# A change to a kernel

A Trainium2 kernel in raw Bass. Each change is traced through the code before it is run; then its result is given, and at the end why.

## The inputs

The reference program's inputs, by name, type and shape:

~~~text
x: float32 [8, 512, 512]
ctx_1024: float32 [8, 77, 512]
L0_xattn_Wq: float32 [512, 512]
L0_xattn_bq: float32 [512]
L0_xattn_Wk: float32 [512, 512]
L0_xattn_bk: float32 [512]
L0_xattn_Wv: float32 [512, 512]
L0_xattn_bv: float32 [512]
L0_xattn_Wo: float32 [512, 512]
L0_xattn_bo: float32 [512]
L0_ffn_ln1_weight: float32 [512]
L0_ffn_ln1_bias: float32 [512]
L0_ffn_ln2_weight: float32 [512]
L0_ffn_ln2_bias: float32 [512]
L0_ffn_qkv_weight: float32 [768, 512]
L0_ffn_proj_weight: float32 [512, 512]
L0_ffn_router_weight: float32 [512, 8]
L0_ffn_moe_w1: float32 [8, 512, 1024]
L0_ffn_moe_w2: float32 [8, 1024, 512]
~~~

## The kernel

This version passes the check below. Parts that the changes do not touch are left out, as marked.

~~~python
from contextlib import ExitStack
import concourse.bass as bass
from concourse import mybir
F32 = mybir.dt.float32
F32R = mybir.dt.float32r
I32 = mybir.dt.int32
F16 = mybir.dt.float16
ALU = mybir.AluOpType
ACT = mybir.ActivationFunctionType
X = mybir.AxisListType.X
P = 128
S = 8
L = 512
D = 512
KT = D // P
H = 16
DH = D // H
SK = 77
NKV = 4
# ... lines 20 to 22 left out
NT = S * NC
N = S * L
E = 8
# ... lines 26 to 29 left out
NBLK = E * BPE
GB = 2
GPE = BPE // GB
# ... lines 33 to 36 left out
TB = 32
FX = 7
# ... lines 39 to 66 left out
def need(engine, sem, value):
    if not isinstance(value, int) or value > 0:
        engine.wait_ge(sem, value)
def need_apart(engine, *waits):
    waits = [(sem, v if isinstance(v, int) else engine.to_reg(v)) for sem, v in waits]
    if not all(isinstance(v, int) for _, v in waits):
# ... lines 73 to 77 left out
def build(nc, a, out):
    x2d = a["x"].rearrange("b l d -> (b l) d")
# ... lines 80 to 83 left out
    with whole:
# ... lines 85 to 109 left out
        with main:
            build_main(nc, a, x2d, mid, out2d, z2d, small, logits, tops, choice, rows, weights, groups, keeper(main), sem)
# ... lines 112 to 114 left out
LP = 4
FF = LP + 10
STEPS = NT + FF + 6
EARLY_LOW = FF + 1
KEY_BANKS = (6, 7, 0, 1, 2, 3, 4, 5)
# ... lines 120 to 128 stand in the diff
    return i - lag if 0 <= i - lag < NT else None
# ... lines 130 to 142 stand in the diff
    return [job for job in jobs if job[1] is not None]
def own_bank(kind, t, j):
    if kind == "q":
# ... lines 146 to 152 stand in the diff
def psum_plan():
    place, ousted, user, turn = {}, {}, [None] * 8, [0, 3]
    def take(job, banks):
        place[job] = banks[0]
# ... lines 157 to 159 left out
    for n in range(8):
        take(("key", n, 0), [KEY_BANKS[n]])
# ... lines 162 to 165 left out
        for kind, t, j, half in psum_jobs(i):
# ... lines 167 to 174 left out
def build_main(nc, a, x2d, mid, out2d, z2d, small, logits, tops, choice, row_table, weights, groups, sb, sem):
    ident, ln1w, ln1b, ln2w, ln2b, bq, bk, mask, blocks, tmask = (
        small[n] for n in ("ident", "ln1w", "ln1b", "ln2w", "ln2b", "bq", "bk", "mask", "blocks", "tmask"))
    wr = small["wr"].rearrange("p (k e) -> p k e", e=E)
    wq = [sb("wq_hi", [P, KT, D], F32R), sb("wq_lo", [P, KT, D], F32R)]
    wo = [sb("wo_hi", [P, KT, D], F32R), sb("wo_lo", [P, KT, D], F32R)]
    kT = sb("kT", [P, KT, S * SK])
    va = sb("va", [SK, S, H, DH])
    bo = sb("bo", [P, D])
    xa = sb("xa", [P, 3, D])
    xc = sb("xc", [P, 2, D])
    xT = [sb("xT_hi", [P, KT, 2 * P], F32R), sb("xT_lo", [P, KT, 2 * P], F32R)]
    qT = sb("qT", [P, KT, 2 * P])
    pr = sb("pr", [P, 2, 4, 4, SK])
    pT = sb("pT", [SK, 4, 4, P])
# ... lines 190 to 195 stand in the diff
    expo = sb("expo", [P, 2])
    fx = sb("fx", [P, FX, D])
# ... lines 198 to 200 left out
    shared_space = sb("ctx_then_block", [P, KT * S * SK + KT * D])
# ... lines 202 to 211 left out
    cT = part(0, [KT, S * SK])
    rv = part(KT * S * SK, [KT, D])
# ... lines 214 to 216 left out
    hq, kbd = part(3072, [NKV, P]), part(3584, [NKV, 4, TB])
    vn = part(4096, [2, P])
    vbd = sb("vbd", [P, NKV, 4, DH])
    stage = fx[:, FX - 1, :]
    bv = vbd[:, :, :, :].rearrange("p g j d -> p (g j d)")
    rk = h1[:, :, 0:D]
    rpj = h1[:, :, 0:D]
    rq = fx[:, 0:4, :]
    rqkv = fx[:, 0:6, :].rearrange("p a d -> p (a d)").rearrange("p (k n) -> p k n", k=KT)
# ... lines 226 to 238 left out
    with main_psum:
        ps = main_psum.enter_context(nc.psum_tensor("main_ps", [P, 8, 512], F32))
        small_in, wv_in, wq_in, wo_in, qkv_in, pj_in, bias_in, tok_in = (
            sem(n) for n in ("small_in", "wv_in", "wq_in", "wo_in", "qkv_in", "pj_in", "bias_in", "tok_in"))
        keys_in = [sem(f"keys_in{k}") for k in range(KT)]
        xa_in = [sem(f"xa_in{n}") for n in range(3)]
        xc_in = [sem(f"xc_in{n}") for n in range(2)]
        fx_in = [sem(f"fx_in{n}") for n in range(FX)]
# ... lines 247 to 253 stand in the diff
                 "o2_mm ao_done a_hi a_lo pj_mm h0_done h1_done stat_h rstd_h z2_done base_done z2t_mm y2_done "
                 "lg_mm lg_evac cleared dve_link pool_link "
# ... lines 256 to 258 left out
        va_in = [sem(f"va_in{b}") for b in range(VB)]
        place, ousted = psum_plan()
        read_out = {
# ... lines 262 to 265 left out
            "s": lambda t, j: (s["shifted"], 2 * t + 2),
            "pv": lambda t, j: (s["o_lo"], t + 1), "z2t": lambda t, j: (s["y2_done"], 4 * t + 4),
            "pj": lambda t, j: (s["h1_done"], t + 1), "p2t": lambda t, j: (s["p2t_evac"], t + 1),
            "qkv": lambda t, j: (s["k_turned" if j else "q_turned"], t + 1),
            "lg": lambda t, j: (s["lg_evac"], t + 1), "wo": lambda t, j: (s["x2_done"], t + 1),
        }
        def bank(kind, t, j=0):
# ... lines 273 to 279 stand in the diff
            first = (f // 8) * P + (f % 8) * 16 + 4 * j
            return dram.rearrange("(s l) d -> s l d", l=L)[:, first:first + 4, :]
# ... lines 282 to 285 left out
        def split_matmuls(pe, dst, lhs, rhs):
            for k in range(KT):
                for n, (l, r) in enumerate(PASSES):
                    last = pe.matmul(dst, lhs(l, k), rhs(r, k), start=k == 0 and n == 0,
                                     stop=k == KT - 1 and n == 2)
            return last
        def parts(ap):
            return ap.rearrange("p (k n) -> p k n", k=KT)
        def value_rows(b):
            found = []
            for seq in range(S):
                first, end = max(seq * SK, P * b), min((seq + 1) * SK, P * (b + 1))
                if first < end:
                    found.append((seq, first - P * b, first - seq * SK, end - first))
            return found
        def weight_piece(i):
            n = i - 3
# ... lines 303 to 310 stand in the diff
        def _(sp):
            def load_x(t):
                need(sp, s["xt_mm"], t - 2)
                sp.dma_start(xa[:, t % 3, :], x2d[row0(t):row0(t) + P, :]).then_inc(xa_in[t % 3], 16)
            for k in range(KT):
                sp.dma_start(cT[:, k, :], a["ctx_columns"][:, k, :]).then_inc(keys_in[k], 16)
                sp.dma_start(rk[:, k, :], a["wk_rows"][:, k, :]).then_inc(keys_in[k], 16)
# ... lines 318 to 323 left out
            sp.dma_start(rv, a["wv_rows"]).then_inc(wv_in, 16)
            sp.dma_start(ro, a["wo_rows"]).then_inc(wo_in, 16)
            sp.wait_ge(s["wq_lo"], 1)
            sp.dma_start(rqkv, a["qkv_rows"]).then_inc(qkv_in, 16)
            sp.wait_ge(s["key_mm"], 8)
            sp.dma_start(rpj, a["proj_rows"]).then_inc(pj_in, 16)
# ... lines 330 to 345 stand in the diff
                    for j in range(4):
                        sp.dma_start(block_rows(z2d, f, j), h1[TB * j:TB * (j + 1), f % 4, :])\
# ... lines 348 to 355 left out
                if t is not None:
                    sp.wait_ge(s["x2_done"], t + 1)
                    sp.dma_start(mid[row0(t):row0(t) + P, :], x2[:, t % 2, :]).then_inc(x2_out[t % 2], 16)
# ... lines 359 to 381 left out
        def _(pool):
# ... lines 383 to 410 left out
            for i in range(STEPS):
# ... lines 412 to 428 left out
                if i == 2:
                    pool.wait_ge(s["wo_hi"], 1)
                    pool.tensor_tensor(wo[1][:, :, :], ro, wo[0][:, :, :].bitcast(F32), ALU.subtract)\
                        .then_inc(s["wo_lo"], 1)
                f = tile(i, FF)
                if f is not None:
                    pool.wait_ge(s["z_hi"], f + 1)
                    need(pool, s["qkv_mm"], 2 * (f - 1))
# ... lines 437 to 443 stand in the diff
                    shape = [P, NKV, 4, DH]
                    pool.tensor_tensor(vbd[:, :, :, :],
                                       bc(vn[:, f % 2, :].rearrange("p (g d) -> p g d", g=NKV), 2, shape),
                                       blocks.unsqueeze(1).unsqueeze(3).to_broadcast(shape), ALU.mult)\
                        .then_inc(s["v_spread"], 1)
                t = tile(i, LP)
                if t is not None:
                    pool.wait_ge(bias_in, 32)
                    pool.wait_ge(xc_in[t % 2], 16 * (t // 2 + 1))
                    pool.tensor_tensor(xc[:, t % 2, :], xc[:, t % 2, :], bo[:, :], ALU.add).then_inc(s["bias_x"], 1)
# ... lines 454 to 483 left out
                if piece is not None:
                    n, raw, halves, _ = piece
                    pool.wait_ge(s["piece_hi"], n + 1)
                    pool.tensor_tensor(halves[1], raw, halves[0].bitcast(F32), ALU.subtract).then_inc(s["piece_lo"], 1)
                if i == 11:
                    pool.wait_ge(s["val_mm"], VB)
                    pool.memset(kbd, 0.0).then_inc(s["cleared"], 1)
                if i == LATE:
                    pool.wait_ge(s["x2_done"], NT)
                    pool.memset(groups["xg"][:, :, :, :], 0.0).then_inc(s["xg_cleared"], 1)
                for j in FIRST_PIECES.get(i - 1, ()):
                    if j < 6:
                        weights["low"](pool, 0, 0, j)
            pool.wait_ge(s["xg_cleared"], 1)
        @block.scalar
        def _(act):
            def norm_x(t):
# ... lines 501 to 506 stand in the diff
            act.activation(wq[0][:, :, :], rq, ACT.Copy).then_inc(s["wq_hi"], 1)
            def exponentials(i):
                t = tile(i, 2)
                if t is not None:
                    for half in range(2):
# ... lines 512 to 517 stand in the diff
                    act.wait_ge(s["pv_mm"], t + 1)
                    need(act, s["wo_mm"], t)
                    act.activation(oT[0][:, :, :], parts(bank("pv", t)), ACT.Copy).then_inc(s["o_hi"], 1)
            act.dma_start(x2[0:TB, 0, 0:P], a["token_sel"]).then_inc(tok_in, 16)
            act.dma_start(x2[0:TB, 1, :], a["token_mask"]).then_inc(tok_in, 16)
# ... lines 523 to 534 stand in the diff
                    act.activation(token_mask[:, :], x2[0:TB, 1, :], ACT.Copy).then_inc(s["tok_done"], 1)
                    act.wait_ge(wo_in, 16)
                    act.activation(wo[0][:, :, :], ro, ACT.Copy).then_inc(s["wo_hi"], 1)
                t = tile(i, LP)
                if t is not None:
                    for j in range(4):
                        act.wait_ge(s["pt_mm"], 4 * t + j + 1)
                        need(act, s["pv_mm"], t)
# ... lines 543 to 548 stand in the diff
                if f is not None:
                    act.wait_ge(s["p2t_mm"], f + 1)
                    need(act, s["o2_mm"], f)
                    act.activation(p2T, parts(bank("p2t", f)), ACT.Copy).then_inc(s["p2t_evac"], 1)
                if i % 2 == 0 and tile(i, 2) is not None:
                    t = tile(i, 2)
                    act.wait_ge(small_in, 16)
                    for m in range(KT):
                        if m % 2 == 0:
                            act.wait_ge(s["q_mm"], t + m // 2 + 1)
# ... lines 559 to 562 left out
                if f is not None:
# ... lines 564 to 566 left out
                    for k in range(KT):
                        act.activation(y[:, k, :], bank("zt", f)[:, k * P:(k + 1) * P], ACT.Identity,
                                       bias=ln1b[:, k:k + 1], scale=ln1w[:, k:k + 1]).then_inc(s["y_done"], 1)
                    act.wait_ge(s["y_done"], 4 * f + 4)
                    need(act, s["qkv_mm"], 2 * (f - 1))
                    act.activation(zT[f % 2][0][:, :, :], y, ACT.Copy).then_inc(s["z_hi"], 1)
# ... lines 573 to 576 left out
                if f is not None:
# ... lines 578 to 580 left out
                    need(act, s["piece_lo"], 8)
                    act.activation(h1[:, f % 4, 0:D], fx[:, f % FX, :], ACT.Identity, bias=shift[:, f % 8:f % 8 + 1],
                                   scale=rf[:, f % 8, 1:2]).then_inc(s["h0_done"], 1)
                f = tile(i, FF + 2)
# ... lines 585 to 590 stand in the diff
                    need(act, s["pj_mm"], f)
                    act.activation(aT[0][:, :, :], parts(ao), ACT.Copy).then_inc(s["a_hi"], 1)
# ... lines 593 to 597 left out
                if f is not None:
                    act.wait_ge(s["lg_mm"], f + 1)
                    act.activation(logits[:, f, :], bank("lg", f)[:, 0:E], ACT.Copy).then_inc(s["lg_evac"], 1)
                f = tile(i, FF + 1)
                if f is not None:
                    act.wait_ge(s["qkv_mm"], 2 * f + 2)
                    need(act, s["v_spread"], f - 1)
                    act.activation(vn[:, f % 2, :], bank("qkv", f, 1)[:, P:2 * P], ACT.Copy).then_inc(s["v_kept"], 1)
                t = tile(i, 0)
                if t is not None and i >= FF + 2:
                    norm_x(t)
                f = tile(i, FF + 4)
                if f is not None:
                    act.wait_ge(s["z2t_mm"], f + 1)
                    need(act, s["lg_mm"], f)
                    for k in range(KT):
                        act.activation(y2[:, k, :], bank("z2t", f)[:, k * P:(k + 1) * P], ACT.Identity,
                                       bias=ln2b[:, k:k + 1], scale=ln2w[:, k:k + 1]).then_inc(s["y2_done"], 1)
# ... lines 616 to 636 left out
        def _(dve):
# ... lines 638 to 643 left out
            def stats_x(t):
                dve.wait_ge(xa_in[t % 3], 16 * (t // 3 + 1))
                need(dve, s["stat_x"], t)
                need(dve, s["rstd_x"], t - 1)
                stats(xa[:, t % 3, :], bnx, mvx[:, t % 2, :]).then_inc(s["stat_x"], 1)
# ... lines 649 to 651 left out
            def choose(a, b, third):
                shape = [P, b - a, E]
                ranked = bc(ranks, 1, shape)
                some = equal[:, 0:b - a, :]
                left = rest[:, a:b, :]
                def at_top(k, src):
                    return dve.tensor_tensor(some, src, tops[:, a:b, k:k + 1].to_broadcast(shape), ALU.is_equal)
                def lowest(k):
                    chained(dve.tensor_tensor(some, some, ranked, ALU.mult))
                    chained(dve.tensor_reduce(first[:, k, a:b], some, X, ALU.max))
                def mark(k):
                    return dve.tensor_tensor(hot[:, k, a:b, :], bc(first[:, k, a:b], 2, shape), ranked, ALU.is_equal)
                if third in (0, None):
                    dve.wait_ge(s["consts_done"], 1)
                    chained(at_top(0, logits[:, a:b, :]))
                    lowest(0)
                if third in (1, None):
                    chained(mark(0))
                    chained(dve.scalar_tensor_tensor(left, hot[:, 0, a:b, :], HUGE, logits[:, a:b, :], ALU.mult, ALU.add))
                    chained(at_top(1, left))
                if third in (2, None):
                    lowest(1)
                    chained(mark(1))
                    dve.tensor_tensor(choice["both"][:, a:b, :], hot[:, 0, a:b, :], hot[:, 1, a:b, :], ALU.add)\
                       .then_inc(s["counted"], 1)
# ... lines 677 to 685 left out
                dve.tensor_tensor(choice["both"][:, t, :], hot[:, 0, t, :], hot[:, 1, t, :], ALU.add)\
# ... lines 687 to 719 left out
            def write_rows():
                table = ps[:, place["table", 0, 0], 0:NBLK]
                empty, negative, token = (choice[c] for c in ("empty", "negative", "token"))
                dve.wait_ge(s["tabled"], 2 * NT // BATCH)
                dve.tensor_scalar(negative, table, 0.0, N / 2.0 - 1, ALU.is_lt, ALU.add)
                chained(dve.tensor_scalar(empty, table, 0.0, 2.0 * N - (N / 2.0 - 1), ALU.is_equal, ALU.mult))
# ... lines 726 to 733 stand in the diff
            def take_keys(first, end):
                for n in range(first, end):
                    m, h = divmod(n, 2)
                    dve.wait_ge(s["key_mm"], n + 1)
                    dve.tensor_scalar(kT[:, m, h * HC:(h + 1) * HC], bank("key", n)[:, 0:HC], bk[:, m:m + 1], None,
                                      ALU.add).then_inc(s["key_done"], 1)
            def low_attended(i):
                t = tile(i, LP + 1)
                if t is not None:
                    dve.wait_ge(s["o_hi"], t + 1)
                    dve.tensor_tensor(oT[1][:, :, :], parts(bank("pv", t)), oT[0][:, :, :].bitcast(F32),
                                      ALU.subtract).then_inc(s["o_lo"], 1)
# ... lines 746 to 750 left out
                    dve.tensor_tensor(xT[1][:, :, half], parts(bank("xt", t)), xT[0][:, :, half].bitcast(F32),
                                      ALU.subtract).then_inc(s["xt_lo"], 1)
            take_keys(0, 6)
            def norm_z(i):
                f = tile(i, FF - 1)
                if f is not None:
                    dve.wait_ge(s["rstd_f"], f + 1)
                    dve.wait_ge(s["val_mm"], VB)
                    need(dve, s["zt_mm"], f)
                    dve.tensor_scalar(z, fx[:, f % FX, :], mvf[:, f % 2, 0:1], rf[:, f % 8, 0:1],
                                      ALU.subtract, ALU.mult).then_inc(s["z_done"], 1)
# ... lines 762 to 767 left out
            for i in range(STEPS):
                if i == 2:
                    take_keys(6, 8)
                if i == 0 or i > EARLY_LOW + 1:
# ... lines 772 to 782 stand in the diff
                    dve.wait_ge(s["pj_mm"], f + 1)
                    dve.tensor_tensor(h1[:, f % 4, 0:D], bank("pj", f), h1[:, f % 4, 0:D], ALU.add)\
# ... lines 785 to 788 left out
                if t is not None and i > EARLY_LOW:
                    stats_x(t)
                t = tile(i, LP + 1)
                if t is not None:
                    dve.wait_ge(s["wo_mm"], t + 1)
                    dve.wait_ge(s["bias_x"], t + 1)
                    dve.wait_ge(s["tok_done"], 1)
                    need(dve, x2_out[t % 2], 16 * (t // 2))
                    dve.tensor_tensor(x2[:, t % 2, :], bank("wo", t), xc[:, t % 2, :], ALU.add)\
                       .then_inc(s["x2_done"], 1)
# ... lines 799 to 801 left out
                if f is not None:
                    dve.wait_ge(s["s2_mm"], f + 1)
                    scores = bank("s2", f).rearrange("p (b k) -> p b k", b=16)
                    need(dve, s["p2t_mm"], f)
                    if i <= LATE:
# ... lines 807 to 809 left out
                f = tile(i, FF + 3)
                if f is not None:
# ... lines 812 to 819 stand in the diff
                        dve.wait_ge(va_in[b - 1], 16 * len(value_rows(b - 1)))
                    n = min(P, S * SK - P * b)
                    dve.tensor_tensor(stage[0:n, :], bank("val", b)[0:n, :], bv[0:n, :], ALU.add)\
                       .then_inc(s["val_done"], 1)
                t = tile(i, 2)
                if t is not None:
                    dve.wait_ge(s["s_mm"], t + 1)
                    dve.wait_ge(s["wo_lo"], 1)
# ... lines 828 to 834 left out
                if f is not None:
                    dve.wait_ge(s["a_hi"], f + 1)
                    dve.tensor_tensor(aT[1][:, :, :], parts(ao), aT[0][:, :, :].bitcast(F32),
                                      ALU.subtract).then_inc(s["a_lo"], 1)
                if t is not None:
                    need(dve, s["pt_mm"], 4 * (t - 1))
                    for half in range(2):
                        if i <= FF and half == (0 if t < S else 1):
                            sooner(i + 1)
                        dve.tensor_tensor(pr[:, t % 2, 2 * half:2 * half + 2, :, :],
                                          scores[:, 2 * half:2 * half + 2, :, :],
                                          bc(nm[:, 8 * half:8 * half + 8].rearrange("p (b g) -> p b g", b=2), 3,
                                             [P, 2, 4, SK]), ALU.add).then_inc(s["shifted"], 1)
                f = tile(i, FF + 4)
                if f is not None:
                    dve.wait_ge(s["rstd_h"], f + 1)
# ... lines 851 to 856 stand in the diff
                    need(dve, s["shared2"], f - 1)
                    chained(dve.tensor_reduce(den2[:, :], p2, X, ALU.add))
# ... lines 859 to 868 stand in the diff
                        k_turn = dve.transpose(kbd[rows, :, j, :],
                                               bank("qkv", f, 1)[rows, 0:P].rearrange("p (g d) -> p g d", g=NKV))
                    k_turn.then_inc(s["k_turned"], 1)
# ... lines 872 to 875 left out
                if f is not None:
                    dve.wait_ge(s["lg_evac"], f + 1)
                    chained(dve.max(tops[:, f, :], logits[:, f, :]))
                    need(dve, s["gap_exp"], f - 1)
# ... lines 880 to 885 stand in the diff
                    later(i + 1)
                t = tile(i, -1)
                if t is not None and 0 < i <= EARLY_LOW:
                    stats_x(t)
# ... lines 890 to 907 left out
        def _(pe):
            def transposes(kind, t, src):
                bank_free(pe, kind, t)
                for k in range(KT):
                    last = pe.transpose(bank(kind, t)[:, k * P:(k + 1) * P], src[:, k * P:(k + 1) * P], ident)
                return last
# ... lines 914 to 919 stand in the diff
                if a == 0:
                    bank_free(pe, "place", 0)
                pe.wait_ge(s["counted"], batches)
                for f in range(a, b):
# ... lines 924 to 926 left out
                        pe.matmul(places[:, f + 1:NT, :], same_seq, bc(both, 1, [P, NT - 1 - f, E]), start=False,
                                  stop=False)
# ... lines 929 to 945 stand in the diff
                if tp is not None:
                    for b in range(4):
                        pe.wait_ge(s["shared"], 2 * tp + b // 2 + 1)
                        bank_free(pe, "pt", tp, b)
                        for g in range(4):
                            last = pe.transpose(bank("pt", tp, b)[0:SK, g * P:(g + 1) * P], pr[:, tp % 2, b, g, :],
                                                ident)
                        last.then_inc(s["pt_mm"], 1)
# ... lines 954 to 959 stand in the diff
                    for j in range(2):
                        bank_free(pe, "q", tq, j)
                        for m in range(2):
                            cols = slice((2 * j + m) * P, (2 * j + m + 1) * P)
                            last = split_matmuls(pe, bank("q", tq, j)[:, m * 256:(m + 1) * 256],
                                                 lambda h, k: wq[h][:, k, cols], lambda h, k: xT[h][:, k, :])
                        last.then_inc(s["q_mm"], 1)
# ... lines 967 to 975 left out
                if fs is not None:
# ... lines 977 to 982 left out
                    for g in range(NKV):
                        last = pe.matmul(bank("s2", fs)[:, g * P:(g + 1) * P], hq[:, g, :],
                                         kbd[:, g, :, :].rearrange("p j k -> p (j k)"),
                                         start=i <= LATE, stop=i <= LATE or g == NKV - 1)
                    last.then_inc(s["s2_mm"], 1)
                if fo is not None:
                    pe.wait_ge(s["p2t_evac"], fo + 1)
                    pe.wait_ge(s["v_spread"], fo + 1)
                    bank_free(pe, "o2", fo)
                    for g in range(NKV):
                        last = pe.matmul(bank("o2", fo)[:, g * P:(g + 1) * P], p2T[:, g, :],
                                         vbd[:, g, :, :].rearrange("p j d -> p (j d)"), start=True, stop=True)
# ... lines 995 to 1009 stand in the diff
                    bank_free(pe, "s", tq)
                    for g in range(4):
                        for b in range(4):
                            rows = slice(b * DH, (b + 1) * DH)
                            last = pe.matmul(ps[:, b, g * SK:(g + 1) * SK],
                                             qT[rows, g, (tq % 2) * P:(tq % 2 + 1) * P],
                                             kT[rows, g, (tq % S) * SK:(tq % S + 1) * SK], start=True, stop=True)
                    last.then_inc(s["s_mm"], 1)
                if fq is not None:
                    pe.wait_ge(s["piece_lo"], 8)
# ... lines 1020 to 1023 left out
                for k in range(KT):
                    if fq is not None:
                        for n, (l, r) in enumerate(PASSES):
                            last = pe.matmul(bank("qkv", fq, 0), zT[fq % 2][l][:, k, :], wqkv[r][:, k, 0:D],
# ... lines 1028 to 1030 left out
                    if fr is not None:
                        pe.wait_ge(s["y2_done"], 4 * fr + k + 1)
                        last = pe.matmul(bank("lg", fr)[:, 0:E], y2[:, k, :], wr[:, k, :], start=k == 0,
# ... lines 1034 to 1043 left out
                if tp is not None:
# ... lines 1045 to 1049 left out
                    for g in range(4):
                        for b in range(4):
                            last = pe.matmul(bank("pv", tp)[b * DH:(b + 1) * DH, g * P:(g + 1) * P],
# ... lines 1053 to 1062 left out
            for b in range(2 * NT // BATCH):
                pe.wait_ge(s["hots"], b + 1)
                for n in range(BATCH):
                    last = pe.matmul(ps[:, place["table", 0, 0], 0:NBLK], choice["hot_row"][:, b % 2, :, n],
# ... lines 1067 to 1083 left out
CH = 8
PER = 2 * GPE
TURN = (2, 3, 1, 4, 0)
def table_col(g, b):
    e, turn = divmod(g.s, GPE)
    at = At(g.c, g.off - turn + TURN[turn], PER)
    return at.count(GB, b)
def expert_weights(a, sb, sem):
# ... lines 1092 to 1100 left out
    def weights_free(engine, c, p, j):
        if isinstance(c, int) and c == 0:
            return
        last = At(c, GPE * p - GPE - 1, PER)
# ... lines 1105 to 1125 left out
    def low(pool, c, p, j):
        n = At(c, CH * p + j, 2 * CH)
        pool.wait_ge(s["w_hi"], n.count(1, 1))
        weights_free(pool, c, p, j)
        pool.tensor_tensor(weight_piece(p, 1, j), raw[:, j % 2, :],
                           weight_piece(p, 0, j).bitcast(F32), ALU.subtract).then_inc(s["w_lo"], 1)
    return {"w1": w1, "w2": w2, "load": load, "high": high, "low": low, "counts": s}
def build_experts(nc, out2d, z2d, small, rows_table, weights, groups, sb, sem):
    ident, ln2w, ln2b = small["ident"], small["ln2w"], small["ln2b"]
    w1, w2, load, high, low = (weights[n] for n in ("w1", "w2", "load", "high", "low"))
# ... lines 1136 to 1139 left out
    xT = [[sb(f"gT_{p}{h}", [P, KT, GB * P], F32R) for h in range(2)] for p in range(2)]
# ... lines 1141 to 1143 left out
    W = GB * P
    with ExitStack() as st:
        pT = st.enter_context(nc.psum_tensor("gather_ps", [P, GB, 512], F32))
        pH = st.enter_context(nc.psum_tensor("hidden_ps", [P, 4, 512], F32))
        pY = st.enter_context(nc.psum_tensor("expert_ps", [P, GB, 512], F32))
# ... lines 1149 to 1167 left out
        def _(sp):
# ... lines 1169 to 1174 left out
        def weights_free(engine, c, p, j):
            if isinstance(c, int) and c == 0:
                return
            last = At(c, GPE * p - GPE - 1, PER)
# ... lines 1179 to 1182 left out
        def split_pieces(c, i):
# ... lines 1184 to 1186 left out
            at = (0, 2, 4, 6, 7, 8)
            return [(c, p, j) for j in range(at[g], at[g + 1])]
        @block.gpsimd
        def _(pool):
# ... lines 1191 to 1195 left out
            def step(c, i):
# ... lines 1197 to 1211 left out
                if g.within(NG):
                    need(pool, scattered[GB - 1], g.count(16))
                    for k in range(GB):
                        need_apart(pool, (s["summed"], g.count(GB, k + 1)))
# ... lines 1216 to 1221 stand in the diff
            for k in range(GB):
                pool.wait_ge(scattered[k], 16 * NG)
        @block.scalar
        def _(act):
# ... lines 1226 to 1245 left out
        def _(dve):
# ... lines 1247 to 1283 left out
        def _(pe):
            def turn_rows(c, i):
                g = At(c, i - 4, PER)
                if g.within(NG):
                    need(pe, s["yk_done"], g.count(KT))
                    for k in range(GB):
                        pe.wait_ge(gathered[g.s % 2][k], g.turns(2, 16, 16))
                        for m in range(KT):
                            last = pe.transpose(pT[:, k, m * P:(m + 1) * P], xg[:, g.s % 2, k, m * P:(m + 1) * P],
# ... lines 1293 to 1296 left out
            def step(c, i):
                g = At(c, i - 6, PER)
                if g.within(NG):
# ... lines 1300 to 1304 left out
                    with pe.If(row < N):
                        for q in range(4):
                            need(pe, s["gelu"], g.count(4, q - 3))
                            for f in range(2):
                                cols = slice((2 * q + f) * P, (2 * q + f + 1) * P)
                                for k in range(KT):
                                    if q == 0 and f == 0:
                                        pe.wait_ge(s["xt_lo"], g.count(KT, k + 1))
                                    for n, (l, r) in enumerate(PASSES):
                                        last = pe.matmul(pH[:, q, f * W:(f + 1) * W], w1[p][l][:, k, cols],
# ... lines 1315 to 1328 left out
                if g.within(NG):
# ... lines 1330 to 1335 left out
                    with pe.If(row < N):
                        for k in range(GB):
                            need(pe, s["summed"], g.count(GB, k - 1))
                            for f in range(FT):
                                for n, (l, r) in enumerate(PASSES):
                                    last = pe.matmul(pY[:, k, :], hT[par][l][:, f, k * P:(k + 1) * P],
# ... lines 1342 to 1352 left out
def constants(np):
# ... lines 1354 to 1357 left out
    place = block * 4 + pos
# ... lines 1359 to 1403 left out
~~~

## The check

Each version is built for the chip and then run in the instruction-level simulator with its race detector on. The run must end, and the outputs must be finite and agree with the reference within bounds. A version can fail by a data race, a semaphore race, a deadlock, NaN or inf, wrong values, a read of memory that it has not written, or a refusal by the build. The simulator fills memory that was never written with NaN and refuses most reads of bytes that still belong to an earlier tile.

## Change 1, to the kernel above

~~~diff
--- before.py
+++ after.py
@@ -120,9 +120,11 @@
 LATE = NT + LP + 2
 FIRST_PIECES = {LATE: (0,), LATE + 2: (1,), LATE + 4: (2,), LATE + 6: (3,), LATE + 7: (4,), LATE + 8: (5,),
                 LATE + 9: (6,), LATE + 10: (7,)}
-LATE_LOW = {LATE + 11: 6, LATE + 12: 7}
+LATE_LOW = {LATE + 11: 6}
 VB = -(-S * SK // P)
-CHOICES = {STEPS - 7: (0, 26, 0), STEPS - 6: (0, 26, 1), STEPS - 5: (0, 26, 2), STEPS - 2: (26, 31, None)}
+VALUES = {2: ((0, 0), (1, 2)), 3: ((2, 2),), 4: ((3, -1), (4, 2))}
+VALUE_BANKS = (4, 5, 4, 6, 5)
+CHOICES = {STEPS - 7: (0, 26, 0), STEPS - 6: (0, 26, 1), STEPS - 5: (0, 26, 2), STEPS - 3: (26, 31, None)}
 COUNTS = {STEPS - 4: (0, 9, 1), STEPS - 3: (9, 18, 1), STEPS - 2: (18, 26, 1), STEPS - 1: (26, 31, 2)}
 PASSES = ((0, 0), (0, 1), (1, 0))
 def tile(i, lag):
@@ -130,13 +132,15 @@
 def psum_jobs(i):
     tx, tq, tp, tw = tile(i, 1), tile(i, 2), tile(i, LP), tile(i, LP + 1)
     fz, fq, fs, fo, ft, fr = (tile(i, FF + n) for n in range(6))
-    jobs = [("xt", tx, 0, 1)] + [("pt", tp, j, 0) for j in range(4)] + [("p2t", fo, 0, 0)]
+    def values(stage):
+        return [("val", b, 0, 1) for b, at in VALUES.get(i, ()) if at == stage]
+    jobs = values(-1) + [("xt", tx, 0, 1)] + [("pt", tp, j, 0) for j in range(4)] + [("p2t", fo, 0, 0)]
+    jobs += values(0)
     if i % 2 == 0:
         jobs += [("q", tq, 0, 0), ("q", tq, 1, 0)]
     jobs += [("wo", tw, 0, 1), ("zt", fz, 0, 0)] if i == FF + 1 else [("zt", fz, 0, 0), ("wo", tw, 0, 1)]
     jobs += [("s2", fs, 0, 1), ("o2", fo, 0, 1)]
-    if 0 <= i - 2 < VB:
-        jobs += [("val", i - 2, 0, 1)]
+    jobs += values(2)
     jobs += [("s", tq, 0, 0), ("qkv", fq, 0, 1),
              ("lg", fr, 0, 1), ("qkv", fq, 1, 1)]
     jobs += [("z2t", ft, 0, 1), ("pv", tp, 0, 1), ("pj", fo, 0, 1)]
@@ -146,7 +150,9 @@
         return j
     if kind == "zt":
         return 2
-    if kind in ("pt", "val"):
+    if kind == "val":
+        return VALUE_BANKS[t]
+    if kind == "pt":
         return 4 + j % 2
     odd = {"xt": t, "pv": t + LP - 1, "wo": t + LP + 1}[kind] % 2
     return 6 + odd
@@ -190,6 +196,7 @@
     oT = [sb("oT_hi", [P, KT, P], F32R), sb("oT_lo", [P, KT, P], F32R)]
     x2 = sb("x2", [P, 2, D])
     wqkv = [sb("wqkv_hi", [P, KT, QKV], F32R), sb("wqkv_lo", [P, KT, QKV], F32R)]
+    cTh = [w[:, :, 0:S * SK] for w in wqkv]
     wpj = [sb("wpj_hi", [P, KT, D], F32R), sb("wpj_lo", [P, KT, D], F32R)]
     token_sel = sb("token_sel", [TB, P], F32R)
     token_mask = sb("token_mask", [TB, 16 * TB], F32R)
@@ -247,7 +254,7 @@
         x2_out = [sem(f"x2_out{n}") for n in range(2)]
         z2_out = [sem(f"z2_out{n}") for n in range(4)]
         base_out = [sem(f"base_out{n}") for n in range(FX)]
-        names = ("tok_done key_mm key_done val_mm val_done wq_hi wq_lo wo_hi wo_lo piece_hi piece_lo "
+        names = ("tok_done key_hi key_lo key_mm key_done val_mm val_done wq_hi wq_lo wo_hi wo_lo piece_hi piece_lo "
                  "stat_x rstd_x normed_x xt_mm xt_hi xt_lo q_mm q_evac s_mm shifted exp_done rec_done shared pt_mm "
                  "pt_evac pv_mm o_hi o_lo wo_mm bias_x x2_done stat_f rstd_f shift_f z_done zt_mm y_done z_hi z_lo "
                  "qkv_mm q_turned k_turned v_kept v_spread s2_mm s2_sub exp2 rec2_done shared2 p2t_mm p2t_evac "
@@ -273,7 +280,10 @@
             return ps[:, place[kind, t, j], :]
         def bank_free(pe, kind, t, j=0):
             for old, t_old, j_old in ousted[kind, t, j]:
-                pe.wait_ge(*read_out[old](t_old, j_old))
+                if old == "s" and kind != "s" and place[kind, t, j] < 2:
+                    pe.wait_ge(s["shifted"], 2 * t_old + 1)
+                else:
+                    pe.wait_ge(*read_out[old](t_old, j_old))
         def row0(t):
             return (t % S) * L + (t // S) * P
         def block_rows(dram, f, j):
@@ -303,8 +313,8 @@
             if not 0 <= n < 8:
                 return None
             if n < 4:
-                return n, rqkv[:, n, :], [w[:, n, :] for w in wqkv], qkv_in
-            return n, rpj[:, n - 4, :], [w[:, n - 4, :] for w in wpj], pj_in
+                return n, rpj[:, n, :], [w[:, n, :] for w in wpj], pj_in
+            return n, rqkv[:, n - 4, :], [w[:, n - 4, :] for w in wqkv], qkv_in
         HC = S * SK // 2
         block = main_psum.enter_context(nc.Block())
         @block.sync
@@ -330,16 +340,15 @@
             for i in range(STEPS):
                 if 0 < i < NT - 2:
                     load_x(i + 2)
-                b = i - 3
-                if 0 <= b < VB:
+                t = tile(i, LP)
+                if t is not None:
+                    need(sp, s["x2_done"], t - 1)
+                    sp.dma_start(xc[:, t % 2, :], x2d[row0(t):row0(t) + P, :]).then_inc(xc_in[t % 2], 16)
+                for b, _ in VALUES.get(i - 1, ()):
                     sp.wait_ge(s["val_done"], b + 1)
                     for seq, row, key, n in value_rows(b):
                         sp.dma_start(va[key:key + n, seq, :, :].rearrange("p h d -> p (h d)"), stage[row:row + n, :])\
                           .then_inc(va_in[b], 16)
-                t = tile(i, LP)
-                if t is not None:
-                    need(sp, s["x2_done"], t - 1)
-                    sp.dma_start(xc[:, t % 2, :], x2d[row0(t):row0(t) + P, :]).then_inc(xc_in[t % 2], 16)
                 f = tile(i, FF + 6)
                 if f is not None:
                     sp.wait_ge(s["weighed"], f + 1)
@@ -437,7 +446,7 @@
                     pool.tensor_tensor(zT[f % 2][1][:, :, :], y, zT[f % 2][0][:, :, :].bitcast(F32), ALU.subtract)\
                         .then_inc(s["z_lo"], 1)
                 f = tile(i, FF + 2)
-                if f is not None:
+                if f is not None and i <= LATE:
                     pool.wait_ge(s["v_kept"], f + 1)
                     pool.wait_ge(s["val_done"], VB)
                     need(pool, s["o2_mm"], f)
@@ -501,6 +510,10 @@
                 act.wait_ge(s["rstd_x"], t + 1)
                 act.activation(xa[:, t % 3, :], xa[:, t % 3, :], ACT.Identity, bias=shift_x[:, t % 2:t % 2 + 1],
                                scale=rx[:, t % 2:t % 2 + 1]).then_inc(s["normed_x"], 1)
+            for k in range(KT):
+                act.wait_ge(keys_in[k], 32)
+                act.activation(cTh[0][:, k, :], cT[:, k, :], ACT.Copy)
+                act.activation(wpj[0][:, k, :], rk[:, k, :], ACT.Copy).then_inc(s["key_hi"], 1)
             for t in range(2):
                 norm_x(t)
             act.wait_ge(wq_in, 16)
@@ -512,6 +525,13 @@
                         act.wait_ge(s["shifted"], 2 * t + half + 1)
                         shares = pr[:, t % 2, 2 * half:2 * half + 2, :, :]
                         act.activation(shares, shares, ACT.Exp, scale=SCALE).then_inc(s["exp_done"], 1)
+            def normed_high(i):
+                t = tile(i, 1)
+                if t is not None:
+                    act.wait_ge(s["xt_mm"], t + 1)
+                    need(act, s["q_mm"], 2 * (t // 2))
+                    act.activation(xT[0][:, :, (t % 2) * P:(t % 2 + 1) * P], parts(bank("xt", t)), ACT.Copy)\
+                        .then_inc(s["xt_hi"], 1)
             def high_halves(i):
                 t = tile(i, LP)
                 if t is not None:
@@ -523,12 +543,9 @@
             act.dma_start(bv, a["L0_xattn_bv"].partition_broadcast(P)).then_inc(bias_in, 16)
             act.dma_start(bo[:, :], a["L0_xattn_bo"].partition_broadcast(P)).then_inc(bias_in, 16)
             for i in range(STEPS):
-                t = tile(i, 1)
-                if t is not None:
-                    act.wait_ge(s["xt_mm"], t + 1)
-                    need(act, s["q_mm"], 2 * (t // 2))
-                    act.activation(xT[0][:, :, (t % 2) * P:(t % 2 + 1) * P], parts(bank("xt", t)), ACT.Copy)\
-                        .then_inc(s["xt_hi"], 1)
+                turned_first = i % 2 == 1 and LP <= i <= FF
+                if not turned_first:
+                    normed_high(i)
                 if i == 2:
                     act.wait_ge(tok_in, 32)
                     act.activation(token_sel[:, :], x2[0:TB, 0, 0:P], ACT.Copy)
@@ -543,6 +560,8 @@
                         act.activation(pT[:, j, :, :],
                                        bank("pt", t, j)[0:SK, :].rearrange("p (g n) -> p g n", g=4),
                                        ACT.Copy).then_inc(s["pt_evac"], 1)
+                if turned_first:
+                    normed_high(i)
                 if 0 < i <= FF:
                     exponentials(i - 1)
                 f = tile(i, FF + 3)
@@ -585,6 +604,14 @@
                 if f is not None:
                     act.wait_ge(s["s2_sub"], f + 1)
                     act.activation(p2, p2, ACT.Exp, scale=SCALE).then_inc(s["exp2"], 1)
+                    if i > LATE:
+                        act.wait_ge(s["v_kept"], f + 1)
+                        act.wait_ge(s["v_spread"], f)
+                        need(act, s["o2_mm"], f)
+                        for b in range(4):
+                            last = act.activation(vbd[:, :, b, :], vn[:, f % 2, :].rearrange("p (g d) -> p g d", g=NKV),
+                                                  ACT.Copy, scale=blocks[:, b:b + 1])
+                        last.then_inc(s["v_spread"], 1)
                 f = tile(i, FF + 3)
                 if f is not None:
                     act.wait_ge(s["ao_done"], f + 1)
@@ -726,8 +753,13 @@
                 chained(dve.tensor_tensor(token, table, empty, ALU.add))
                 chained(dve.tensor_tensor(token, token, negative, ALU.add))
                 chained(dve.tensor_copy(row_table[:, :], token))
-            for t in range(2):
-                stats_x(t)
+            for k in range(KT):
+                dve.wait_ge(s["key_hi"], k + 1)
+                dve.tensor_tensor(cTh[1][:, k, :], cT[:, k, :], cTh[0][:, k, :].bitcast(F32), ALU.subtract)
+                dve.tensor_tensor(wpj[1][:, k, :], rk[:, k, :], wpj[0][:, k, :].bitcast(F32), ALU.subtract)\
+                   .then_inc(s["key_lo"], 1)
+                if k % 2 == 1:
+                    stats_x(k // 2)
             dve.wait_ge(s["wq_hi"], 1)
             dve.tensor_tensor(wq[1][:, :, :], rq, wq[0][:, :, :].bitcast(F32), ALU.subtract).then_inc(s["wq_lo"], 1)
             dve.wait_ge(small_in, 16)
@@ -772,11 +804,11 @@
                     low_attended(i)
                     low_normed(i)
                 sooner, later = (low_attended, low_normed) if i % 2 == 0 else (low_normed, low_attended)
+                if i in CHOICES and i < STEPS - 3:
+                    choose(*CHOICES[i])
                 if i in LATE_LOW:
                     dve.wait_ge(weights["counts"]["w_lo"], LATE_LOW[i])
                     weights["low"](dve, 0, 0, LATE_LOW[i])
-                if i in CHOICES:
-                    choose(*CHOICES[i])
                 f = tile(i, FF + 4)
                 if f is not None:
                     dve.wait_ge(s["h0_done"], f + 1)
@@ -812,8 +844,7 @@
                     dve.wait_ge(s["o2_mm"], f + 1)
                     need(dve, s["a_lo"], f)
                     dve.transpose(ao, bank("o2", f)).then_inc(s["ao_done"], 1)
-                b = i - 2
-                if 0 <= b < VB:
+                for b, _ in VALUES.get(i, ()):
                     dve.wait_ge(s["val_mm"], b + 1)
                     dve.wait_ge(bias_in, 32)
                     if b > 0:
@@ -851,6 +882,12 @@
                     dve.wait_ge(s["base_done"], f + 1)
                     dve.tensor_scalar(h1[:, f % 4, 0:D], h1[:, f % 4, 0:D], mvh[:, f % 2, 0:1], rh[:, f % 2:f % 2 + 1],
                                       ALU.subtract, ALU.mult).then_inc(s["z2_done"], 1)
+                f = tile(i, FF + 1)
+                if f is not None:
+                    dve.wait_ge(s["qkv_mm"], 2 * f + 1)
+                    dve.wait_ge(s["cleared"], 1)
+                    need(dve, s["s2_mm"], f)
+                    dve.transpose(hq, parts(bank("qkv", f, 0))).then_inc(s["q_turned"], 1)
                 f = tile(i, FF + 2)
                 if f is not None:
                     dve.wait_ge(s["exp2"], f + 1)
@@ -859,10 +896,6 @@
                     dve.reciprocal(rec2[:, f % 2, :], den2[:, :]).then_inc(s["rec2_done"], 1)
                 f = tile(i, FF + 1)
                 if f is not None:
-                    dve.wait_ge(s["qkv_mm"], 2 * f + 1)
-                    dve.wait_ge(s["cleared"], 1)
-                    need(dve, s["s2_mm"], f)
-                    dve.transpose(hq, parts(bank("qkv", f, 0))).then_inc(s["q_turned"], 1)
                     dve.wait_ge(s["v_kept"], f + 1)
                     for j in range(4):
                         rows = slice(TB * j, TB * (j + 1))
@@ -880,6 +913,8 @@
                     dve.tensor_tensor(gap[:, f % 2:f % 2 + 1], tops[:, f, 1:2], tops[:, f, 0:1], ALU.subtract).then_inc(s["gap"], 1)
                 if i <= LATE:
                     stats_f(i)
+                if i in CHOICES and i >= STEPS - 3:
+                    choose(*CHOICES[i])
                 if i <= FF:
                     if t is None:
                         sooner(i + 1)
@@ -914,6 +949,16 @@
             def turn_z(f):
                 pe.wait_ge(s["z_done"], f + 1)
                 transposes("zt", f, z).then_inc(s["zt_mm"], 1)
+            def values(i, stage):
+                for b, at in VALUES.get(i, ()):
+                    if at == stage:
+                        pe.wait_ge(wv_in, 16)
+                        bank_free(pe, "val", b)
+                        n = min(P, S * SK - P * b)
+                        for k in range(KT):
+                            last = pe.matmul(bank("val", b)[0:n, :], cT[:, k, P * b:P * b + n], rv[:, k, :],
+                                             start=k == 0, stop=k == KT - 1)
+                        last.then_inc(s["val_mm"], 1)
             def count_places(a, b, batches):
                 ahead, same_seq, lower_seq = (choice["orders"][:, m * P:(m + 1) * P] for m in range(3))
                 places = ps[:, place["place", 0, 0], 0:NT * E].rearrange("p (t e) -> p t e", e=E)
@@ -929,17 +974,22 @@
                     last = pe.matmul(places[:, f, :], ahead, both, start=False, stop=f == NT - 1)
                 return last
             for k in range(KT):
-                pe.wait_ge(keys_in[k], 32)
-                for n in range(8):
-                    m, h = divmod(n, 2)
-                    last = pe.matmul(bank("key", n)[:, 0:HC], rk[:, k, m * P:(m + 1) * P], cT[:, k, h * HC:(h + 1) * HC],
-                                     start=k == 0, stop=k == KT - 1)
-                    if k == KT - 1:
-                        last.then_inc(s["key_mm"], 1)
+                pe.wait_ge(s["key_hi"], k + 1)
+                for n_pass, (w, c) in enumerate(PASSES):
+                    if n_pass == 1:
+                        pe.wait_ge(s["key_lo"], k + 1)
+                    for n in range(8):
+                        m, h = divmod(n, 2)
+                        final = k == KT - 1 and n_pass == 2
+                        last = pe.matmul(bank("key", n)[:, 0:HC], wpj[w][:, k, m * P:(m + 1) * P],
+                                         cTh[c][:, k, h * HC:(h + 1) * HC], start=k == 0 and n_pass == 0, stop=final)
+                        if final:
+                            last.then_inc(s["key_mm"], 1)
             pe.wait_ge(small_in, 16)
             for i in range(STEPS):
                 tx, tq, tp, tw = tile(i, 1), tile(i, 2), tile(i, LP), tile(i, LP + 1)
                 fz, fq, fs, fo, ft, fr = (tile(i, FF + n) for n in range(6))
+                values(i, -1)
                 if tx is not None:
                     pe.wait_ge(s["normed_x"], tx + 1)
                     transposes("xt", tx, xa[:, tx % 3, :]).then_inc(s["xt_mm"], 1)
@@ -954,6 +1004,7 @@
                 if fo is not None:
                     pe.wait_ge(s["shared2"], fo + 1)
                     transposes("p2t", fo, p2.rearrange("p b k -> p (b k)")).then_inc(s["p2t_mm"], 1)
+                values(i, 0)
                 if i % 2 == 0 and tq is not None:
                     pe.wait_ge(s["xt_lo"], tq + 2)
                     pe.wait_ge(s["wq_lo"], 1)
@@ -995,15 +1046,7 @@
                     last.then_inc(s["o2_mm"], 1)
                 if i in COUNTS:
                     count_places(*COUNTS[i])
-                b = i - 2
-                if 0 <= b < VB:
-                    pe.wait_ge(wv_in, 16)
-                    bank_free(pe, "val", b)
-                    n = min(P, S * SK - P * b)
-                    for k in range(KT):
-                        last = pe.matmul(bank("val", b)[0:n, :], cT[:, k, P * b:P * b + n], rv[:, k, :],
-                                         start=k == 0, stop=k == KT - 1)
-                    last.then_inc(s["val_mm"], 1)
+                values(i, 2)
                 if tq is not None:
                     pe.wait_ge(s["q_evac"], 4 * (tq // 2) + 4)
                     pe.wait_ge(s["key_done"], 8)
@@ -1216,6 +1259,8 @@
                         pool.indirect_dma_start(out=out2d[:, :], out_offset=rows(g, k), in_=og[:, k, :],
                                                 in_offset=None, bounds_check=N - 1, oob_is_err=False,
                                                 compute_op=ALU.add).then_inc(scattered[k], 16)
+                if isinstance(c, int) and c == 0 and i == 5:
+                    low(pool, 0, 0, CH - 1)
                 for piece in split_pieces(c, i):
                     low(pool, *piece)
             pipeline(pool, step)
~~~

### Trace

1. Hunks, in order.
- Constants: `LATE_LOW` loses piece 7; `VALUES` and `VALUE_BANKS` place the val jobs; the last `CHOICES` entry moves to `STEPS - 3`.
- `psum_jobs`, `own_bank`: val goes to stages -1, 0, 2 and banks 4, 5, 4, 6, 5.
- `cTh` views `wqkv`; new semaphores `key_hi`, `key_lo`.
- `bank_free`: a bank below 2 ousting "s" waits `shifted` at 2t+1.
- `weight_piece`: wpj is now n 0..3, wqkv n 4..7.
- SP: xc load before the va DMAs.
- Pool: `v_spread` only for `i <= LATE`; ACT does it afterwards.
- ACT: key high halves; `normed_high` after pt evacuation on some steps.
- DVE: key low halves, choose order, val loop, `q_turned` earlier.
- PE: three-pass keys, `values(i, stage)`.
- Expert pool: `low(pool, 0, 0, CH - 1)` at c=0, i=5.

2. Key halves. ACT waits `keys_in[k]` 32, writes `cTh[0]` and `wpj[0]`, increments `key_hi`. DVE waits `key_hi` k+1 and writes both low halves, with `key_lo` on the second. PE waits `key_hi` k+1, and `key_lo` k+1 before pass 1. Every byte is written before it is read. The slice 0:616 needs QKV ≥ 616; `bank("qkv", f, 1)[:, P:2 * P]` beside `0:D` implies 768. Each key bank has one `start` (k=0, pass 0) and one `stop`, 308 columns in one 2 KiB bank. The Trainium skill's PSUM page says a start clears a whole bank's bits; each bank holds one group, so no partial sum is lost.

3. When are the borrowed weights overwritten? ACT piece 0 (i=3) writes `wpj[0]` after `pj_in`, whose DMA follows `sp.wait_ge(s["key_mm"], 8)`. That covers all key matmuls, the last of which followed `key_lo` 4. Pieces 4..7 into wqkv come later on the same ACT queue; pool writes low halves after `piece_hi`. Does rk outlive its readers? The rpj DMA has the same wait. Closed.

4. rqkv lies in fx[0:6] and is now read until piece 7, step 10. The fx block loads are left out. Block 0 covers 16 rows of each sequence, so tiles 0..7 of mid. Tile 7's x2 (DVE step 12) waits `bias_x` 8, issued by pool at step 11 after `piece_lo` 8 of step 10. A load ordered after those mid stores is also after the raw reads, in partition-local pool work. h1 is still guarded by `need(act, s["piece_lo"], 8)`.

5. Val, step 2. b0 takes bank 4 after xt(1) and waits key 6; b1 takes bank 5 and waits key 7. DVE runs `take_keys(6, 8)` at the start of its step 2. Before that it needs `low_normed(2)`, hence xt(1), which PE issues ahead of `values(i, 0)`. No cycle. DVE's b1 waits `va_in[0]`, sent at SP step 3 after `load_x(5)`, which needs `xt_mm` 3, PE step 3. That needs normed_x 3, from `stats_x(2)` at DVE step 1, and bank 6 released by xt(0). PE step 2's q needs `xt_lo` 2 (DVE step 1), and s needs `key_done` 8. It proceeds while DVE waits.

6. Step 4: does b4 deadlock? b3 is first on PE, bank 6, ousting xt(2): `xt_lo` 3 from DVE step 2. DVE b3 waits `va_in[2]`, SP step 4, after `load_x(6)`: `xt_mm` 4, which PE issues right after b3. b4 at stage 2 takes bank 5 after pt(0) j=3, released by ACT. DVE b4 waits `va_in[3]`, SP step 5, after `load_x(7)`: `xt_mm` 5, which is xt(4) at PE step 5, bank 6, waiting val_done 4. DVE posts val_done 4 with b3, before b4. PE must finish step 4 without DVE: s(2) waits `shifted` 4 (DVE step 3) and q_evac on ACT; pv(0) uses bank 7 after xt(3), `xt_lo` 4 (end of DVE step 3). normed_x 5 comes from `stats_x(4)` at DVE step 3. ACT `exponentials(3)` wants tile 1's `shifted`, also step 3. The chain closes. pv's va waits are left out; seq 0 uses rows of b0 only.

7. Plan order against issue order: values(-1), xt, pt, p2t, values(0), q, wo/zt, s2, o2, values(2), s. PE calls match. The xc load now precedes the va DMA; at step 5 its `need` value is 0 and is skipped.

8. `bank_free` with `2 * t_old + 1`: `scores[:, 2 * half:2 * half + 2]` for half 0 reads banks 0 and 1, and the earlier maximum is behind it on DVE. For place below 2 this is the last read; s itself and zt in bank 2 keep the full wait.

9. `turned_first` (i = 5, 7, ..., 13): ACT takes pt evacuation first. It needs `shared` of tile i-4, while DVE at step i-1 waits in `low_normed(i)` for `xt_hi`. On even DVE steps `low_normed` is `later`, near the end of the step. Where the tile reciprocal stands is left out, so whether it precedes that point cannot be read. Printed lines show no cycle, and pt_mm itself follows only xt on PE.

10. ACT `v_spread`, i > LATE. First f = 23; pool's last is f = 22 at i = LATE. ACT waits `v_spread` f, so the two engines' increments are ordered. It waits `o2_mm` f, the previous vbd reader: o2(f-1) in PE's same step needs `p2t_evac` f, already posted earlier in ACT's step, and `v_spread` f. No cycle. vn[f % 2] was written by ACT a step earlier with its `v_kept` waited for. `blocks[:, b:b + 1]` is a [P,1] scale, and the ScalarE page allows a per-partition scale; shapes [P,4,32] agree. The last of four in-order writes increments.

11. `q_turned` moves before the exp2 reduction. It waits `qkv_mm` 2f+1 of PE's same step; p2t there uses `shared2` from the preceding step's reciprocal, so qkv does not need the delayed reduction. `s2_mm` f was already awaited by the score subtraction.

12. Choose at `STEPS - 3` = NT+FF+3: lag FF+5 gives f = 30, and `chained(dve.max(tops...))` stands just above, so 26..30 are complete. `counted` reaches 2 before the `STEPS - 1` count, and the `STEPS - 4` to `STEPS - 2` counts need only 1.

13. Piece 7 on pool at i=5: `low` waits `w_hi` and increments `w_lo` after DVE's piece 6 of the main block. PE's first expert matmuls are at i=6 (`At(c, i - 6, PER)`). Where `split_pieces` begins and which `w_lo` loads await are left out; nothing printed puts pieces 8 or 9 before i=5.

14. No printed line fails. The riskiest access is the key halves living in wqkv and wpj, closed by `sp.wait_ge(s["key_mm"], 8)`; next is b4's chain, closed by val_done 4 coming before b4. What remains open is a deadlock from step 9 or 13, on unseen lines. The forecast is a pass.

Verdict before the run: it passes the check (chance of passing: 77 in 100).

### Result

The version passed the check.

## Why change 1 passed

A near version failed with a data race:

~~~text
PsumBankConflict: PSUM bank conflict (core 0): PE WRITE(main_ps) and the earlier DVE READ(main_ps) both use PSUM bank 2, partitions 0-31, and nothing orders them: the earlier instruction is DVE instruction #31 and engine PE is only synchronized with DVE instructions through #30.
Prior Instruction I-4612 : DVE TensorTensor out=[dt.float32@pr_set+616:[[2464, 128], [1, 616]]] in=[dt.float32@main_ps_set+1024:[[4096, 128], [512, 2], [1, 308]], dt.float32@nm_set+8:[[16, 128], [1, 8], [0, 77]]] op=AluOpType.add  update:S[shifted]++1
[cut]
~~~

From that version to this one (the hunks that bear on the fault; 4 others are left out):

~~~diff
--- before.py
+++ after.py
@@ -281,5 +281,5 @@
         def bank_free(pe, kind, t, j=0):
             for old, t_old, j_old in ousted[kind, t, j]:
-                if old == "s" and place[kind, t, j] < 2:
+                if old == "s" and kind != "s" and place[kind, t, j] < 2:
                     pe.wait_ge(s["shifted"], 2 * t_old + 1)
                 else:
~~~

The easiest break is `bank_free`, which now releases an old score tile early, on `s["shifted"]` at `2 * t_old + 1`. That value only says that the first half was read: `scores[:, 2 * half:2 * half + 2, :, :]` with half 0 covers banks 0 and 1.

It suits a one-bank job placed in bank 0 or 1. It does not suit the next "s" job: PE writes `ps[:, b, g * SK:(g + 1) * SK]` for b 0 to 3, while `place[job] = banks[0]` records only one bank. `kind != "s"` sends that job to the full wait, `2 * t + 2`.

The near version lacked that term. Its message shows DVE reading from `main_ps_set+1024`, which is 1024/512 = bank 2, two banks wide, and `nm_set+8`. Its output `pr_set+616` equals 2·4·77. So it is half 1 of an even tile, the second `shifted` increment. PE was synchronized through DVE #30 only, and wrote bank 2. The write is likely the next tile's scores, since the PE instruction is cut.

The deciding rule comes from the code and the message: every bank and quadrant written needs its last reader on another engine ordered before the write, here by a wait. The PSUM page adds that the hardware does not arbitrate between engines on one bank and quadrant.

The trace in hindsight. The forecast was right. Step 8 decided it: half 0 reads banks 0 and 1, and "s itself and zt in bank 2 keep the full wait". It did not say why "s" needs that, namely that its matmuls write all four banks, and step 14 ranked the key halves and b4's chain as riskier. One detail of step 6 is false: it puts `xt_lo` 4 at the end of DVE step 3, but on an odd step `low_normed` is `sooner`, which for t < S is called before the half-0 add. It therefore comes earlier than stated, and the chain still closes. Step 1's summary of `bank_free` leaves out the `kind != "s"` term, which step 8 takes into account. Step 4 (fx loads), step 6 (pv's va waits), step 9 (the tile reciprocal) and step 13 (`split_pieces`) rested on left-out lines and said so. Step 12's "lag FF+5" for the DVE maximum also rests on an omitted line; printed is FF+5 for PE's `fr`. The pass settles the deadlock doubts of steps 9 and 13 for the simulator.

To carry over. When a PSUM wait is relaxed to a partial-read count chosen by a job's first bank, check every job kind that reaches it for all the banks it writes. A job spanning banks still being read needs the full count.
